# A change to a kernel

A Trainium2 kernel in raw Bass. Each change is traced through the code before it is run; then its result is given, and at the end why.

## The inputs

From the reference program:

~~~python
kernel_name = 'mk_seq_postln_d1_jaxref_r4_20a0b9'
_drawn_inputs = setup_inputs
def setup_inputs(seed: int=0):
    np.random.seed(seed)
    _w = jnp.asarray
    def _L0_attn_setup():
        import jax, jax.numpy as jnp
        import numpy as np
        HIDDEN = 512
        KEY = 512
        EPS = 1e-05
        key = jax.random.key(seed)
        k1, k2, k3 = jax.random.split(key, 3)
        B, S = (4, 512)
        x = jax.random.normal(k1, (B, S, HIDDEN), dtype=jnp.float32)
        bq = 1.0 / np.sqrt(HIDDEN)
        qkv = jax.random.uniform(k2, (HIDDEN, KEY * 3), minval=-bq, maxval=bq, dtype=jnp.float32)
        bo = 1.0 / np.sqrt(KEY)
        o_proj = jax.random.uniform(k3, (KEY, HIDDEN), minval=-bo, maxval=bo, dtype=jnp.float32)
        gamma = jnp.ones((HIDDEN,), dtype=jnp.float32)
        beta = jnp.zeros((HIDDEN,), dtype=jnp.float32)
        return {'x': x, 'qkv': qkv, 'o_proj': o_proj, 'gamma': gamma, 'beta': beta}
    _L0_attn_in = _L0_attn_setup()
    def _L0_ffn_setup():
        import jax, jax.numpy as jnp
        import numpy as np
        TOP_K = 2
        key = jax.random.key(seed)
        ks = jax.random.split(key, 5)
        B, S, D, INTER, E = (4, 512, 512, 512, 8)
        x = jax.random.normal(ks[0], (B, S, D), dtype=jnp.float32)
        w1 = jax.random.normal(ks[1], (INTER, D), dtype=jnp.float32) * (1.0 / np.sqrt(D))
        w3 = jax.random.normal(ks[2], (INTER, INTER), dtype=jnp.float32) * (1.0 / np.sqrt(INTER))
        w2 = jax.random.normal(ks[3], (D, INTER), dtype=jnp.float32) * (1.0 / np.sqrt(INTER))
        wr = jax.random.normal(ks[4], (E, D), dtype=jnp.float32) * (1.0 / np.sqrt(D))
        return {'x': x, 'w1': w1, 'w3': w3, 'w2': w2, 'wr': wr}
    _L0_ffn_in = _L0_ffn_setup()
    _d = {'L0_attn_x': _L0_attn_in['x'], 'L0_attn_qkv': _L0_attn_in['qkv'], 'L0_attn_o_proj': _L0_attn_in['o_proj'], 'L0_attn_gamma': _L0_attn_in['gamma'], 'L0_attn_beta': _L0_attn_in['beta'], 'L0_ffn_w1': _L0_ffn_in['w1'], 'L0_ffn_w3': _L0_ffn_in['w3'], 'L0_ffn_w2': _L0_ffn_in['w2'], 'L0_ffn_wr': _L0_ffn_in['wr']}
    _x0 = _d['L0_attn_x']
    _d['L0_attn_x'] = jax.random.normal(jax.random.fold_in(jax.random.key(seed), 1), (4, 2048, 512), dtype=_x0.dtype)
    del _x0
    return _d
def setup_inputs(seed=0):
    import zlib
    import numpy as np
    out = dict(_drawn_inputs(seed))
    spreads = {'L0_attn_gamma': (1.0, 0.6), 'L0_attn_beta': (0.0, 0.504)}
    factors = {'L0_attn_qkv': 3.067, 'L0_attn_o_proj': 2.912, 'L0_ffn_w1': 8.0, 'L0_ffn_wr': 8.0}
    for name, (base, spread) in spreads.items():
        noise = np.random.default_rng([zlib.crc32(name.encode()), seed]).standard_normal(out[name].shape)
        drawn = base * np.exp(spread * noise) if base else spread * noise
        out[name] = jnp.asarray(drawn.astype(out[name].dtype))
    for name, factor in factors.items():
        out[name] = (out[name] * factor).astype(out[name].dtype)
    return out
~~~

## The kernel

This version passes the check below. Parts that the changes do not touch are left out, as marked.

~~~python
from contextlib import ExitStack
import concourse.bass as bass
from concourse import mybir
from concourse.alu_op_type import AluOpType as ALU
F32 = mybir.dt.float32
F32R = mybir.dt.float32r
BF16 = mybir.dt.bfloat16
U32 = mybir.dt.uint32
ACT = mybir.ActivationFunctionType
AX = mybir.AxisListType
P = 128
D = 512
DC = D // P
EPS = 1e-5
MASKED = -3.0e38
E = 8
TOP_K = 2
DMA = 16
def attention_mlp(nc, x, wq_t, wk_t, wv_t, wo, gamma, beta, w1_t, w3_t, w2_t, wr_t, out):
    B, S = 4, x.shape[0] // 4
    TILES = S // P
    GROUP = 4
    GROUPS = TILES // GROUP
    SCALE = float(D) ** -0.5
    def chunks(t):
        return t // GROUP + 1
    def key_start(t, c):
        return GROUP * P * c - (P if c == chunks(t) - 1 and t % GROUP == 0 and t else 0)
    def width(t, c):
        return (key_start(t, c + 1) if c + 1 < chunks(t) else (t + 1) * P) - key_start(t, c)
    SLOTS = 4
    USES = TILES // SLOTS
    BEFORE = [sum(chunks(u) for u in range(t)) for t in range(TILES + 1)]
    CHUNKS = BEFORE[TILES]
    x1_scratch = nc.dram_tensor("x1_scratch", [B * S, D], F32, kind="Internal").ap()
    with ExitStack() as whole:
        def sb(name, shape, dt=F32, ctx=whole):
            return ctx.enter_context(nc.sbuf_tensor(name, shape, dt))
        def sem(name):
            return whole.enter_context(nc.semaphore(name))
        psum = whole.enter_context(nc.psum_tensor("psum", [P, 8, 512], F32))
        ident = sb("ident", [P, P])
        ident_bf = sb("ident_bf", [P, P], BF16)
        mask_bf = sb("mask_bf", [P, P], BF16)
        unused = sb("unused", [P, 1])
        minus_half = sb("minus_half", [P, 2])
# ... lines 47 to 88 left out
        ATTN = 6
        XBANK = 7
# ... lines 91 to 94 left out
        PARTS = (slice(0, 1), slice(1, DC))
# ... lines 96 to 107 left out
        g_projected = sem("g_projected")
        g_hi_ready = sem("g_hi_ready")
# ... lines 110 to 115 left out
        probs_ready = sem("probs_ready")
# ... lines 117 to 134 left out
        PAIRS = TILES // 2
        FIRST_PAIRS = 3
        PEELED = 2
        XUNITS = 4
        def turn_bank(n):
            return TURN0 + n % 2
        TURNS = []
        for t in range(TILES):
            if t < GROUP:
                TURNS.append(("v", t))
            if t % GROUP == GROUP - 1 and t + 1 < TILES:
                TURNS += [("v", t + 1 + j) for j in range(GROUP)]
            TURNS += [("p", t, c) for c in range(chunks(t))]
        def turn_use(t, c):
            return TURNS.index(("p", t, c))
        def v_use(tile):
            return TURNS.index(("v", tile))
        NG = B * S // (GROUP * P)
# ... lines 153 to 196 left out
        LOGIT = 4
        LOGIT_T = 5
        ACC = 7
        FINAL = 6
# ... lines 201 to 240 left out
        def fold_bank(n):
            return n if n < 7 else 3
        def h2_bank(n):
            return (n + 2) % 4
        def split_product(pe, bank, ws, w_lo, ms, m_lo_, first, last, n=512):
            o = psum[:, bank, 0:n]
            pe.matmul(o, ws, ms, start=first, stop=False, skip_group_check=True)
            pe.matmul(o, w_lo, ms, start=False, stop=False, skip_group_check=True)
            return pe.matmul(o, ws, m_lo_, start=False, stop=last, skip_group_check=True)
        block = whole.enter_context(nc.Block())
        start_at_one = [*out_stored, out_ready, shift_ready, xt_ready, affine_ready, probs_turned, pv_done, probs_ready, pt_ready,
                        attn_read, h2_ready, h1_hi_ready, h2_hi_ready, logits_copied]
        @block.sync
        def _(sp):
# ... lines 255 to 264 left out
            def store_x1(b, t):
                sp.wait_ge(x1_ready, b * TILES + t + 1)
                sp.dma_start(x1_scratch[bass.ds(b * S + t * P, P), :], tok[:, t % SLOTS, :]).then_inc(x1_stored[t % SLOTS], DMA)
            def store_out(b, t):
                sp.wait_ge(out_ready, 1 + b * TILES + t + 1)
                sp.dma_start(out[bass.ds(b * S + t * P, P), :], tok[:, t % SLOTS, :]).then_inc(out_stored[t % SLOTS], DMA)
            def tile(b, t, before=True):
                slot = t % SLOTS
                sp.wait_ge(out_stored[slot], 1 + (b * USES + t // SLOTS) * DMA)
                sp.dma_start(tok[:, slot, :], x[bass.ds(b * S + t * P, P), :]).then_inc(res_loaded[slot], DMA)
                if t >= 2:
                    store_x1(b, t - 2)
                elif before:
                    store_x1(b - 1, TILES + t - 2)
                if t >= 3:
                    store_out(b, t - 3)
                elif before:
                    store_out(b - 1, TILES + t - 3)
            for t in range(3):
                tile(0, t, before=False)
            with sp.Fori(0, B - 1) as b:
                for t in range(3, TILES):
# ... lines 287 to 311 left out
        def _(pool):
            pool.memset(ident[:], 0.0).then_inc(consts_memset, 1)
            pool.memset(ident_bf[:], 0.0).then_inc(consts_memset, 1)
            pool.memset(mask_bf[:], 0.0).then_inc(consts_memset, 1)
            pool.wait_ge(consts_memset, 3)
            for m in (ident, ident_bf):
                pool.affine_select(out=m[:], in_=m[:], compare_op=ALU.not_equal, fill=1.0, base=0,
                                   pattern=[[-1, P]], channel_multiplier=1).then_inc(consts_ready, 1)
            pool.affine_select(out=mask_bf[:], in_=mask_bf[:], compare_op=ALU.is_ge, fill=MASKED, base=0,
                               pattern=[[-1, P]], channel_multiplier=1).then_inc(consts_ready, 1)
            pool.memset(minus_half[:], -0.5).then_inc(small_consts_ready, 1)
# ... lines 323 to 325 left out
            def scale_and_shift(a, z, rooted, roots_before, done):
                o = slice(0, z - a)
                pool.tensor_tensor(var_eps[:, a:z], meanvar[:, a:z, 1], eps[:, o], ALU.add).then_inc(rooted, 1)
                pool.tensor_tensor(minus_mean[:, a:z], meanvar[:, a:z, 0], minus_one[:, o], ALU.mult).then_inc(rooted, 1)
                pool.wait_ge(rooted, roots_before + 2)
                pool.tensor_tensor(rstd[:, a:z], var_eps[:, a:z], minus_half[:, o], ALU.pow).then_inc(rooted, 1)
                pool.wait_ge(rooted, roots_before + 3)
                pool.tensor_tensor(shift[:, a:z], minus_mean[:, a:z], rstd[:, a:z], ALU.mult).then_inc(done, 1)
            def norm_x(b, pair):
                n = b * PAIRS + pair
                pool.wait_ge(x_variance, n + 1)
                scale_and_shift(2, 4, x_rstd, n * 3, x_shift)
            def norm_behind(b, t, a=0, z=2):
                n = b * TILES + t
                pool.wait_ge(variance_ready, n + 1)
                if z == 2:
                    pool.wait_ge(out_ready, 1 + n - 1)
                scale_and_shift(a, z, rstd_ready, n * 3, shift_ready)
            def tile(b, t, last=False, before=True):
                g, k = t // GROUP, t % GROUP
                pool.wait_ge(res_loaded[t % SLOTS], (b * USES + t // SLOTS + 1) * DMA)
# ... lines 347 to 362 left out
            def batch(b, last):
                for t in range(PEELED, TILES):
                    tile(b, t, last)
                if not last:
                    for t in range(PEELED):
                        tile(b + 1, t)
            for pair in range(FIRST_PAIRS):
                norm_x(0, pair)
            for t in range(PEELED):
                tile(0, t, before=False)
            with pool.Fori(0, B - 1) as b:
                batch(b, False)
            batch(B - 1, True)
            pool.wait_ge(scores_ready, B * CHUNKS)
            for buffer in (wr_s, gates_s, h2_hi, h2_lo):
# ... lines 378 to 386 left out
            pool.iota(expert_f[:], pattern=[[0, GROUP], [1, E]], base=0, channel_multiplier=0,
                      allow_small_or_imprecise_dtypes=True).then_inc(iota_ready, 1)
            pool.memset(euler[:], 2.718281828459045).then_inc(euler_ready, 1)
            pool.wait_ge(euler_ready, 1)
            norm_behind(B - 1, TILES - 1)
            def exp(i):
                pool.wait_ge(logits_shifted, i + 1)
                pool.tensor_tensor(expo[:], euler[:], shifted[:], ALU.pow).then_inc(exp_ready, 1)
# ... lines 395 to 401 left out
        def _(act):
            def weights_to_hi(pair, chunks_=range(DC)):
                for c in chunks_:
                    for i in (2 * pair, 2 * pair + 1):
                        act.wait_ge(weights_loaded[i][min(c, 1)], DMA)
                        act.activation(raw_hi[i][:, c, :], raw[i][:, c, :], ACT.Copy).then_inc(weights_hi, 1)
            def fold_to_hi(pair):
                for n in range(pair * DC, (pair + 1) * DC):
                    act.wait_ge(fold_done, n + 1)
                    act.activation((m_hi, wvo_hi)[pair][:, n % DC, :], psum[:, fold_bank(n), :], ACT.Copy).then_inc(fold_hi, 1)
            def load_x(b, pair):
                for slot in range(2):
                    act.dma_start(xin[:, slot, :], x[bass.ds(b * S + (2 * pair + slot) * P, P), :]).then_inc(x_loaded[slot], DMA)
            def turn_x(b, g, u, more=True):
                n = g * XUNITS + u
                act.wait_ge(xt_ready, 1 + b * (GROUPS * XUNITS) + n)
# ... lines 418 to 428 left out
            def project_g(b, g):
                for j in range(DC):
                    act.wait_ge(g_projected, b * (GROUPS * DC) + g * DC + j + 1)
                    act.activation(g_hi[:, j, :], psum[:, j, :], ACT.Copy).then_inc(g_hi_ready, 1)
            def normalise(slot, o, y):
                return act.activation(o, y, ACT.Identity, bias=shift[:, slot:slot + 1], scale=rstd[:, slot:slot + 1])
            def norm_x(b, pair):
                act.wait_ge(x_shift, b * PAIRS + pair + 1)
                normalise(2, xin[:, 0, :], xin[:, 0, :])
                normalise(3, xin[:, 1, :], xin[:, 1, :]).then_inc(x_normed, 1)
            def norm_behind(b, t, slots=(0, 1)):
                act.wait_ge(shift_ready, 1 + b * TILES + t + 1)
                if 0 in slots:
                    y = tok[:, t % SLOTS, :]
                    normalise(0, y, y).then_inc(x1_ready, 1)
                if 1 in slots:
                    slot = (t - 1) % SLOTS
                    act.wait_ge(x1_stored[slot], (b * USES + (t - 1) // SLOTS + 1) * DMA)
                    y = tok[:, slot, :]
                    normalise(1, y, y).then_inc(out_ready, 1)
            def project_v(b, tile):
                act.wait_ge(v_projected, b * TILES + tile + 1)
                act.activation(v_hi[:, tile, :], psum[:, turn_bank(v_use(tile)), :], ACT.Copy).then_inc(v_hi_ready, 1)
            def exp(b, t, c):
                if c == 0:
                    act.wait_ge(bias_ready, b * TILES + t + 1)
                w, at = width(t, c), key_start(t, c)
                if t:
                    overlap = [u for u in range(chunks(t - 1)) if key_start(t - 1, u) < at + w]
                    act.wait_ge(probs_turned, 1 + b * CHUNKS + BEFORE[t - 1] + overlap[-1] + 1)
                act.activation(probs[:, at:at + w], psum[:, c, 0:w], ACT.Exp, bias=bias[:, t % 2:t % 2 + 1],
                               scale=SCALE, accum_out=sums4[:, t % 2, c:c + 1]).then_inc(probs_ready, 1)
            def exp_first(b):
                act.wait_ge(bias_ready, (b + 1) * TILES + 1)
                act.wait_ge(probs_turned, 1 + b * CHUNKS + BEFORE[TILES - 1] + 1)
                w = width(0, 0)
                act.activation(probs[:, 0:w], psum[:, 0, 0:w], ACT.Exp, bias=bias[:, 0:1],
                               scale=SCALE, accum_out=sums4[:, 0, 0:1]).then_inc(probs_ready, 1)
            def turn_probs(b, t, c):
                n = BEFORE[t] + c
                act.wait_ge(probs_turned, 1 + b * CHUNKS + n + 1)
                act.wait_ge(pv_done, 1 + b * CHUNKS + max(n - 1, 0))
                w = width(t, c)
                act.activation(pt_hi[:, n % 2, 0:w], psum[:, turn_bank(turn_use(t, c)), 0:w], ACT.Copy).then_inc(pt_hi_ready, 1)
            def load_w13(j):
                for n in (j, j + 1):
                    w = (w1_t, w3_t)[n // DC]
                    act.dma_start(xin[:, n % 2, :], w[n % DC * P:(n % DC + 1) * P, :]).then_inc(w13_loaded[n % 2], DMA)
            def split_w13(j):
                for n in (j, j + 1):
                    act.wait_ge(w13_loaded[n % 2], (n // 2 + 1) * DMA)
                    act.activation((w1_hi, w3_hi)[n // DC][:, n % DC, :], xin[:, n % 2, :], ACT.Copy).then_inc(w13_hi, 1)
            def tile(b, t, last=False, before=True):
                g, k = t // GROUP, t % GROUP
                more = g + 1 < GROUPS
                n_next = chunks(t + 1) if t + 1 < TILES else 0
                turn_probs(b, t, 0)
                if more and k == 0:
                    turn_x(b, g + 1, 0)
                if chunks(t) > 1:
                    turn_probs(b, t, 1)
                if more and k == 0:
# ... lines 491 to 497 left out
                if more and k == 1:
                    norm_x(b, 2 * (g + 1) + 1)
                for c in range(max(chunks(t), n_next)):
                    if c >= 2 and c < chunks(t):
                        turn_probs(b, t, c)
                    if more and k == 2 and c == chunks(t) - 1:
                        turn_x(b, g + 1, 3, more=not (last and g + 2 == GROUPS))
                    if c < n_next:
# ... lines 506 to 549 left out
            def batch(b, last):
                for t in range(PEELED, TILES):
                    tile(b, t, last)
                if not last:
                    for t in range(PEELED):
                        tile(b + 1, t)
# ... lines 556 to 575 left out
            for t in range(PEELED):
                tile(0, t, before=False)
            with act.Fori(0, B - 1) as b:
                batch(b, False)
            batch(B - 1, True)
            def turn_x1(i, c):
                act.wait_ge(x1_turned, i * DC + c + 1)
                act.activation(x1t_hi[:, c, :], psum[:, c, :], ACT.Copy).then_inc(x1t_hi_ready, 1)
            def silu(bank, n, hi, done):
                act.activation(act_f[:, n % 2, :], psum[:, bank, :], ACT.Silu)
                act.activation(hi, psum[:, bank, :], ACT.Silu).then_inc(done, 1)
# ... lines 587 to 611 left out
            with act.Fori(0, NG - 1) as i:
                group(i, False)
            norm_behind(B, 0, (1,))
            group(NG - 1, True)
            act.wait_ge(acc_done, 1)
            act.activation(acc_sb[:], psum[:, ACC, :], ACT.Copy).then_inc(acc_copied, 1)
# ... lines 618 to 621 left out
        def _(dve):
            def carry_wait():
                dve.memset(unused[:], 0.0)
            def weights_to_lo(pair, chunks_=range(DC)):
                for c in chunks_:
                    for k in range(2):
                        i = 2 * pair + k
                        dve.wait_ge(weights_hi, pair * 2 * DC + 2 * c + k + 1)
                        dve.tensor_tensor(raw_lo[i][:, c, :], raw[i][:, c, :], raw_hi[i][:, c, :], ALU.subtract).then_inc(weights_split, 1)
            def fold_to_lo(pair):
                hi, lo = ((m_hi, m_lo), (wvo_hi, wvo_lo))[pair]
                for n in range(pair * DC, (pair + 1) * DC):
                    dve.wait_ge(fold_hi, n + 1)
                    dve.tensor_tensor(lo[:, n % DC, :], psum[:, fold_bank(n), :], hi[:, n % DC, :], ALU.subtract).then_inc(fold_split, 1)
            FIRST_OWN = FIRST_PAIRS + 1 + 8
            OWN = PAIRS + TILES + TILES * 3 + (TILES - GROUP)
            count, last_own = [0], [0]
            at_batch = [0]
            def mine(instruction):
                instruction.then_inc(own, 1)
                count[0] += 1
                dve.wait_ge(own, at_batch[0] * OWN + count[0])
            def statistics(rows_of, a, z, requested):
                for s in range(a, z):
                    done = dve.bn_stats(stats[:, s, :], rows_of(s))
                mine(done)
                carry_wait()
                for s in range(a, z):
                    done = dve.bn_aggr(meanvar[:, s, :], stats[:, s, :])
                done.then_inc(requested, 1)
            def norm_x(b, pair):
                for s in range(2):
                    dve.wait_ge(x_loaded[s], b * (TILES // 2 * DMA) + (pair + 1) * DMA)
                statistics(lambda s: xin[:, s - 2, :], 2, 4, x_variance)
            def split_x(b, g, u):
                at = (GROUP * g + 2 * (u // 2)) * P
                c = 2 * (u % 2)
                n = b * (GROUPS * XUNITS) + g * XUNITS + u + 1
                value = affine[:].rearrange("p (k n) -> p k n", k=2)
                dve.wait_ge(affine_ready, 1 + n)
                dve.tensor_copy(xt_hi[:, c:c + 2, at:at + 256], value).then_inc(xt_hi_ready, 1)
                dve.wait_ge(xt_hi_ready, n)
                dve.tensor_tensor(xt_lo[:, c:c + 2, at:at + 256], value, xt_hi[:, c:c + 2, at:at + 256],
                                  ALU.subtract).then_inc(xt_ready, 1)
            def split_g(b, g):
                for j in range(DC):
                    dve.wait_ge(g_hi_ready, b * (GROUPS * DC) + g * DC + j + 1)
                    dve.tensor_tensor(g_lo[:, j, :], psum[:, j, :], g_hi[:, j, :], ALU.subtract).then_inc(g_ready, 1)
            def split_v(b, tile):
                dve.wait_ge(v_hi_ready, b * TILES + tile + 1)
                dve.tensor_tensor(v_lo[:, tile, :], psum[:, turn_bank(v_use(tile)), :], v_hi[:, tile, :],
                                  ALU.subtract).then_inc(v_ready, 1)
            def split_probs(b, t, c):
                n, w = BEFORE[t] + c, width(t, c)
                dve.wait_ge(pt_hi_ready, b * CHUNKS + n + 1)
                dve.tensor_tensor(pt_lo[:, n % 2, 0:w], psum[:, turn_bank(turn_use(t, c)), 0:w],
                                  pt_hi[:, n % 2, 0:w], ALU.subtract).then_inc(pt_ready, 1)
            def chunk_max(b, t, c):
                dve.wait_ge(scores_ready, b * CHUNKS + BEFORE[t] + c + 1)
                return dve.tensor_reduce((rowmax if chunks(t) == 1 else rowmax4)[:, c:c + 1], psum[:, c, 0:width(t, c)], AX.X, ALU.max)
            def row_bias(b, t):
                mine(chunk_max(b, t, chunks(t) - 1))
                if chunks(t) > 1:
                    mine(dve.tensor_reduce(rowmax[:], rowmax4[:, 0:chunks(t)], AX.X, ALU.max))
                dve.tensor_scalar(bias[:, t % 2:t % 2 + 1], rowmax[:], -SCALE, None, ALU.mult).then_inc(bias_ready, 1)
            def row_sum(b, t):
                dve.wait_ge(probs_ready, 1 + b * CHUNKS + BEFORE[t + 1])
                mine(dve.tensor_reduce(rowsum[:], sums4[:, t % 2, 0:chunks(t)], AX.X, ALU.add))
                mine(dve.reciprocal(rinv[:, t % 2:t % 2 + 1], rowsum[:]))
            def residual(b, t):
                dve.wait_ge(pv_done, 1 + b * CHUNKS + BEFORE[t + 1])
                dve.wait_ge(res_doubled, b * TILES + t + 1)
                y = tok[:, t % SLOTS, :]
                dve.scalar_tensor_tensor(out=y, in0=psum[:, ATTN, :], scalar=rinv[:, t % 2:t % 2 + 1], in1=y,
                                         op0=ALU.mult, op1=ALU.add).then_inc(attn_read, 1)
            def norm_behind(b, t, a=0, z=2):
                if z == 2:
                    dve.wait_ge(shift_ready, 1 + b * TILES + t)
                    dve.wait_ge(x1_ready, b * TILES + t)
                if a == 0:
                    dve.wait_ge(attn_read, 1 + b * TILES + t + 1)
                statistics(lambda s: tok[:, (t - s) % SLOTS, :], a, z, variance_ready)
            def split_w13(j):
                for n in (j, j + 1):
                    dve.wait_ge(w13_hi, n + 1)
                    dve.tensor_tensor((w1_lo, w3_lo)[n // DC][:, n % DC, :], xin[:, n % 2, :], (w1_hi, w3_hi)[n // DC][:, n % DC, :],
                                      ALU.subtract).then_inc(w13_split, 1)
            def tile(b, t, last=False, before=True):
                g, k = t // GROUP, t % GROUP
                more = g + 1 < GROUPS
                if t:
                    residual(b, t - 1)
                if t + 1 < TILES:
                    for c in range(chunks(t + 1) - 1):
                        chunk_max(b, t + 1, c)
                split_probs(b, t, 0)
# ... lines 718 to 721 left out
                row_sum(b, t)
                if chunks(t) > 1:
                    split_probs(b, t, 1)
                if more and k == 0:
# ... lines 726 to 744 left out
                if t == TILES - 1 and not last:
                    split_x(b + 1, 0, 3)
                if chunks(t) > 2:
                    split_probs(b, t, 2)
                if t == TILES - 1 and not last:
                    split_g(b + 1, 0)
                if chunks(t) > 3:
                    split_probs(b, t, 3)
                if t == TILES - 1 and last:
# ... lines 754 to 760 left out
                if more and k == 0:
                    norm_x(b, 2 * (g + 1) + 1)
                if t == TILES - 2 and not last:
                    norm_x(b + 1, 1)
                from_tile = TILES - 1 - GROUP
                if last and from_tile <= t < TILES - 1:
                    split_w13(2 * (t - from_tile))
            def batch(b, last):
                at_batch[0] = b
                count[0] = FIRST_OWN
                for t in range(PEELED, TILES):
                    tile(b, t, last)
                if last:
                    residual(b, TILES - 1)
                    split_first_x1()
                    norm_behind(b, TILES - 1)
                    last_own[0] = count[0]
                else:
                    row_bias(b + 1, 0)
                    norm_x(b + 1, 2)
                    residual(b, TILES - 1)
                    split_v(b + 1, 0)
                    for t in range(PEELED):
                        tile(b + 1, t)
                    assert count[0] == FIRST_OWN + OWN
            def split_wr():
                dve.wait_ge(zeros_ready, 4)
                dve.wait_ge(wr_loaded, DMA)
                dve.tensor_copy(wr_s[:, :, 0:E], wr_raw[:]).then_inc(wr_hi, 1)
                dve.wait_ge(wr_hi, 1)
                dve.tensor_tensor(wr_s[:, :, E:2 * E], wr_raw[:], wr_s[:, :, 0:E], ALU.subtract).then_inc(wr_split, 1)
            def split_first_x1():
                for c in range(DC):
                    dve.wait_ge(x1t_hi_ready, c + 1)
                    dve.tensor_tensor(x1t_lo[:, c, :], psum[:, c, :], x1t_hi[:, c, :], ALU.subtract).then_inc(x1t_ready, 1)
            norm_x(0, 0)
            weights_to_lo(0, range(2))
            split_x(0, 0, 0)
            weights_to_lo(0, range(2, 3))
            split_x(0, 0, 1)
            weights_to_lo(0, range(3, DC))
            norm_x(0, 1)
            weights_to_lo(1, range(2))
            fold_to_lo(0)
            weights_to_lo(1, range(2, DC))
            split_x(0, 0, 2)
            split_x(0, 0, 3)
            fold_to_lo(1)
            norm_x(0, 2)
            split_g(0, 0)
            row_bias(0, 0)
            split_v(0, 0)
            for t in range(PEELED):
                tile(0, t, before=False)
            assert count[0] == FIRST_OWN
            with dve.Fori(0, B - 1) as b:
                batch(b, False)
            batch(B - 1, True)
            dve.wait_ge(iota_ready, 1)
            ROUTE = 15
            def group(i, last):
                count = [0]
                def mine(instruction):
                    instruction.then_inc(rown, 1)
                    count[0] += 1
                    dve.wait_ge(rown, i * ROUTE + count[0])
                def spread(a):
                    return a.unsqueeze(2).to_broadcast([P, GROUP, E])
                def split_x1(c):
                    dve.wait_ge(x1t_hi_ready, (i + 1) * DC + c + 1)
                    dve.tensor_tensor(x1t_lo[:, c, :], psum[:, c, :], x1t_hi[:, c, :], ALU.subtract).then_inc(x1t_ready, 1)
                def split_h2(n):
                    dve.wait_ge(h2_hi_ready, 1 + i * 4 + n + 1)
                    dve.tensor_tensor(h2_lo[:, n % 2, :], act_f[:, n % 2, :], h2_hi[:, n % 2, :], ALU.subtract).then_inc(h2_ready, 1)
                def split_h1(n):
                    dve.wait_ge(h1_hi_ready, 1 + i * 4 + n + 1)
                    dve.tensor_tensor(h1_lo[:, n, :], act_f[:, n % 2, :], h1_hi[:, n, :], ALU.subtract).then_inc(h1_ready, 1)
                dve.wait_ge(logits_product, i + 1)
                dve.tensor_copy(logits_t[:], psum[:, LOGIT, :]).then_inc(logits_copied, 1)
                split_h1(0)
                dve.wait_ge(logits_turned, i + 1)
                halves = psum[:, LOGIT_T, :].rearrange("p (t e) -> p t e", e=P)
                mine(dve.tensor_copy(logits[:], halves[:, :, 0:E]))
                mine(dve.tensor_tensor(logits[:], logits[:], halves[:, :, E:2 * E], ALU.add))
                mine(dve.tensor_reduce(lmax[:], logits[:], AX.X, ALU.max))
                dve.tensor_tensor(shifted[:], logits[:], spread(lmax[:]), ALU.subtract).then_inc(logits_shifted, 1)
                split_h1(1)
                split_h1(2)
                dve.wait_ge(exp_ready, i + 1)
                mine(dve.tensor_reduce(esum[:], expo[:], AX.X, ALU.add))
                mine(dve.reciprocal(erec[:], esum[:]))
                mine(dve.tensor_tensor(route[:], expo[:], spread(erec[:]), ALU.mult))
                carry_wait()
                for t in range(GROUP):
                    largest = dve.max(best[:, t, :], route[:, t, :])
                mine(largest)
                carry_wait()
                for t in range(GROUP):
                    at = dve.max_index(best_at[:, t, :], best[:, t, :], route[:, t, :])
                mine(at)
                split_h1(3)
                mine(dve.tensor_copy(best_at_f[:], best_at[:]))
                for k in range(TOP_K):
                    one_hot = dve.tensor_tensor(chosen[:, k], expert_f[:], best_at_f[:, :, k:k + 1].to_broadcast([P, GROUP, E]), ALU.is_equal)
                mine(one_hot)
                mine(dve.tensor_tensor(picked[:], chosen[:, 0], chosen[:, 1], ALU.add))
                mine(dve.tensor_tensor(kept[:], route[:], picked[:], ALU.mult))
                mine(dve.tensor_reduce(ksum[:], kept[:], AX.X, ALU.add))
                mine(dve.reciprocal(krec[:], ksum[:]))
                dve.wait_ge(gated, i * 4 + 1)
                mine(dve.tensor_tensor(gate_f[:], kept[:], spread(krec[:]), ALU.mult))
                assert count[0] == ROUTE, count[0]
                dve.tensor_copy(gates_s[:, :, 0:E], gate_f[:]).then_inc(gates_ready, 1)
                dve.wait_ge(gates_ready, 2 * i + 1)
                dve.tensor_tensor(gates_s[:, :, E:2 * E], gate_f[:], gates_s[:, :, 0:E], ALU.subtract).then_inc(gates_ready, 1)
                if not last:
                    split_x1(0)
                    split_x1(1)
                for n in range(GROUP):
                    if n == 3 and not last:
                        split_x1(2)
                        split_x1(3)
                    split_h2(n)
            with dve.Fori(0, NG - 1) as i:
                group(i, False)
            at_batch[0], count[0] = B - 1, last_own[0]
            norm_behind(B, 0, 1, 2)
            group(NG - 1, True)
            dve.wait_ge(rows_loaded, DMA)
            dve.wait_ge(rows_product, 1)
            done = NG * ROUTE
            dve.tensor_tensor(rows[:], rows[:], psum[0:E, FINAL, :], ALU.add).then_inc(rown, 1)
            dve.wait_ge(rown, done + 1)
            dve.bn_stats(rstats[:], rows[:]).then_inc(rown, 1)
            dve.wait_ge(rown, done + 2)
            dve.bn_aggr(rmeanvar[:], rstats[:]).then_inc(rown, 1)
            dve.wait_ge(rown, done + 3)
            dve.tensor_scalar(rvar_eps[:], rmeanvar[:, 1:2], EPS, None, ALU.add).then_inc(rows_variance, 1)
            dve.wait_ge(rows_rstd, 1)
            dve.tensor_scalar(rows_out[:], rows[:], rmeanvar[:, 0:1], rrstd[:], ALU.subtract, ALU.mult).then_inc(rows_ready, 1)
        @block.tensor
        def _(pe):
            def fold_weights(pair, chunks_):
                a, w = 2 * pair, 2 * pair + 1
                for c in chunks_:
                    pe.wait_ge(weights_split, pair * 2 * DC + 2 * c + 2)
                    for n in range(DC):
                        if pair == 1 and c == 0 and n == DC - 1:
                            pe.wait_ge(fold_split, DC)
                        rows_at = slice(n * P, (n + 1) * P)
                        last = split_product(pe, fold_bank(pair * DC + n), raw_hi[a][:, c, rows_at], raw_lo[a][:, c, rows_at],
                                             raw_hi[w][:, c, :], raw_lo[w][:, c, :], c == 0, c == DC - 1)
                        if c == DC - 1:
                            last.then_inc(fold_done, 1)
            def turn_x(b, g, u):
                n = g * XUNITS + u
                if u % 2 == 0:
                    pe.wait_ge(x_normed, b * (TILES // 2) + n // 2 + 1)
                pe.wait_ge(affine_ready, 1 + b * (GROUPS * XUNITS) + n)
                for k in range(2):
                    c = 2 * (u % 2) + k
                    for tile in range(2):
                        at = 256 * k + P * tile
                        last = pe.transpose(psum[:, XBANK, at:at + P], xin[:, tile, c * P:(c + 1) * P], ident[:])
                last.then_inc(x_turned, 1)
            def project_g(b, g, first=False):
                pe.wait_ge(probs_ready, 1 + b * CHUNKS + BEFORE[GROUP * g])
                at = slice(GROUP * g * P, GROUP * (g + 1) * P)
                for half in range(2):
                    pe.wait_ge(xt_ready, 1 + b * (GROUPS * XUNITS) + g * XUNITS + 3 + half)
                    for j in range(DC):
                        if first and half == 0 and j in (0, DC - 1):
                            pe.wait_ge(fold_split, (1 if j == 0 else 2) * DC)
                        cols = slice(j * P, (j + 1) * P)
                        for c in (2 * half, 2 * half + 1):
                            last = split_product(pe, j, m_hi[:, c, cols], m_lo[:, c, cols],
                                                 xt_hi[:, c, at], xt_lo[:, c, at], c == 0, c == DC - 1)
                        if half == 1:
                            last.then_inc(g_projected, 1)
            def project_v(b, tile):
                n = v_use(tile)
                free_turn_bank(b, n)
                at = slice(tile * P, (tile + 1) * P)
                for c in range(DC):
                    last = split_product(pe, turn_bank(n), xt_hi[:, c, at], xt_lo[:, c, at],
                                         wvo_hi[:, c, :], wvo_lo[:, c, :], c == 0, c == DC - 1)
                last.then_inc(v_projected, 1)
            def free_turn_bank(b, n):
                if n < 2:
                    pe.wait_ge(pt_ready, 1 + b * CHUNKS)
                elif TURNS[n - 2][0] == "v":
                    pe.wait_ge(v_ready, b * TILES + TURNS[n - 2][1] + 1)
                else:
                    _, t, c = TURNS[n - 2]
                    pe.wait_ge(pt_ready, 1 + b * CHUNKS + BEFORE[t] + c + 1)
            def score(b, t, c):
                pe.wait_ge(probs_ready, 1 + b * CHUNKS + (min(BEFORE[t - 1] + c + 1, BEFORE[t]) if t else 0))
                w = width(t, c)
                q = slice(t % GROUP * P, (t % GROUP + 1) * P)
                keys = slice(key_start(t, c), key_start(t, c) + w)
                for k in range(DC):
                    if c == 0 and t % GROUP == 0:
                        pe.wait_ge(g_ready, b * (GROUPS * DC) + (t // GROUP) * DC + k + 1)
                    last = split_product(pe, c, g_hi[:, k, q], g_lo[:, k, q], xt_hi[:, k, keys], xt_lo[:, k, keys],
                                         k == 0, k == DC - 1, w)
                    if k == 0 and c == chunks(t) - 1:
                        pe.matmul(psum[:, c, w - P:w], ident_bf[:], mask_bf[:], start=False, stop=False, skip_group_check=True)
                last.then_inc(scores_ready, 1)
            def turn_probs(b, t, c):
                n = turn_use(t, c)
                pe.wait_ge(probs_ready, 1 + b * CHUNKS + BEFORE[t] + c + 1)
                free_turn_bank(b, n)
                for k in range(width(t, c) // P):
                    last = pe.transpose(psum[:, turn_bank(n), k * P:(k + 1) * P],
                                        probs[:, key_start(t, c) + k * P:key_start(t, c) + (k + 1) * P], ident[:])
                last.then_inc(probs_turned, 1)
            def attend(b, t, c):
                n = BEFORE[t] + c
                if c == 0:
                    pe.wait_ge(attn_read, 1 + b * TILES + t)
                    if t < GROUP or t % GROUP == 0:
                        pe.wait_ge(v_ready, b * TILES + (t + 1 if t < GROUP else t + GROUP))
                pe.wait_ge(pt_ready, 1 + b * CHUNKS + n + 1)
                blocks = width(t, c) // P
                for k in range(blocks):
                    at = slice(k * P, (k + 1) * P)
                    key = key_start(t, c) // P + k
                    last = split_product(pe, ATTN, pt_hi[:, n % 2, at], pt_lo[:, n % 2, at], v_hi[:, key, :], v_lo[:, key, :],
                                         key == 0, c == chunks(t) - 1 and k == blocks - 1)
                last.then_inc(pv_done, 1)
            def tile(b, t, last=False, before=True):
                g, k = t // GROUP, t % GROUP
                more = g + 1 < GROUPS
                if t + 1 < TILES:
                    for c in range(chunks(t + 1) - 1):
                        score(b, t + 1, c)
                turn_probs(b, t, 0)
                if more and k == 0:
                    turn_x(b, g + 1, 0)
                if t + 1 < TILES:
                    score(b, t + 1, chunks(t + 1) - 1)
                if more and k == 0:
                    turn_x(b, g + 1, 1)
                if more and k == 2:
                    turn_x(b, g + 1, 2)
                if t == TILES - 2 and not last:
                    turn_x(b + 1, 0, 0)
                if t == TILES - 1 and not last:
                    turn_x(b + 1, 0, 2)
                if t + 1 < GROUP:
                    project_v(b, t + 1)
                for c in range(chunks(t)):
                    if c + 1 < chunks(t):
                        turn_probs(b, t, c + 1)
                    if more and k == 2 and c == chunks(t) - 1:
                        turn_x(b, g + 1, 3)
                    if c == 1 and t == TILES - 2 and not last:
                        turn_x(b + 1, 0, 1)
                    if c == 1 and t == TILES - 1 and not last:
                        turn_x(b + 1, 0, 3)
                    attend(b, t, c)
                    if c == 1 and t == TILES - 1 and not last:
                        project_g(b + 1, 0)
                    if c == 2 and t == TILES - 1 and not last:
                        score(b + 1, 0, 0)
                if more and k == 2:
                    project_v(b, GROUP * (g + 1))
                    project_g(b, g + 1)
                    for j in range(1, GROUP):
                        project_v(b, GROUP * (g + 1) + j)
            def batch(b, last):
                for t in range(PEELED, TILES):
                    tile(b, t, last)
                if not last:
                    project_v(b + 1, 0)
                    for t in range(PEELED):
                        tile(b + 1, t)
            pe.wait_ge(consts_ready, 3)
            turn_x(0, 0, 0)
            fold_weights(0, range(1))
            turn_x(0, 0, 1)
            fold_weights(0, range(1, DC))
            turn_x(0, 0, 2)
            fold_weights(1, range(1))
            turn_x(0, 0, 3)
            fold_weights(1, range(1, DC))
            project_g(0, 0, first=True)
            score(0, 0, 0)
            project_v(0, 0)
            for t in range(PEELED):
                tile(0, t, before=False)
            with pe.Fori(0, B - 1) as b:
                batch(b, False)
            batch(B - 1, True)
            def turn_x1(slot, c):
                for t in range(GROUP):
                    last = pe.transpose(psum[:, c, t * P:(t + 1) * P], x1_in[:, slot, t, c * P:(c + 1) * P], ident[:])
                last.then_inc(x1_turned, 1)
            def gate(i, n, before=False):
                if n == 0:
                    pe.wait_ge(gates_ready, 2 * i + 2)
                pe.wait_ge(h2_ready, 1 + i * 4 + (0 if before else n + 1))
                pe.matmul(psum[:, ACC, :], gates_s[:, n, :], h2_hi[:, n % 2, :], start=False, stop=False, skip_group_check=True)
                pe.matmul(psum[:, ACC, :], gates_s[:, n, :], h2_lo[:, n % 2, :], start=False, stop=False, skip_group_check=True).then_inc(gated, 1)
            def group(i, last_group, parity):
                pe.wait_ge(logits_copied, 1 + i)
                for c in range(DC):
                    pe.wait_ge(x1t_ready, i * DC + c + 1)
                    pe.matmul(psum[:, LOGIT, :], wr_s[:, c, :], x1t_hi[:, c, :], start=(c == 0), stop=False)
                    last = pe.matmul(psum[:, LOGIT, :], wr_s[:, c, :], x1t_lo[:, c, :], start=False, stop=(c == DC - 1))
                last.then_inc(logits_product, 1)
                for n in range(DC):
                    if n < 2:
                        pe.wait_ge(h2_hi_ready, 1 + i * 4 - 1 + n)
                    cols = slice(n * P, (n + 1) * P)
                    for c in range(DC):
                        last = split_product(pe, n, w1_hi[:, c, cols], w1_lo[:, c, cols], x1t_hi[:, c, :], x1t_lo[:, c, :], c == 0, c == DC - 1)
                    last.then_inc(h1_product, 1)
                    if n == 0:
                        gate(i, 3, before=True)
                        pe.wait_ge(logits_copied, 1 + i + 1)
                        for t in range(GROUP):
                            last = pe.transpose(psum[:, LOGIT_T, t * P:(t + 1) * P], logits_t[:, t * P:(t + 1) * P], ident[:])
                        last.then_inc(logits_turned, 1)
                if not last_group:
                    pe.wait_ge(x1_loaded[1 - parity], loads(parity))
                    for c in range(2):
                        pe.wait_ge(h1_hi_ready, 1 + i * 4 + c + 1)
                        turn_x1(1 - parity, c)
                for n in range(GROUP):
                    if n == 0:
                        pe.wait_ge(h1_hi_ready, 1 + i * 4 + 3)
                    if n == 2 and not last_group:
                        pe.wait_ge(x1t_ready, (i + 1) * DC + 2)
                    at = slice(n * P, (n + 1) * P)
                    for c in range(DC):
                        if n == 0:
                            pe.wait_ge(h1_ready, i * 4 + c + 1)
                        if n >= 2 and c == 1:
                            gate(i, n - 2)
                        last = split_product(pe, h2_bank(n), h1_hi[:, c, at], h1_lo[:, c, at], w3_hi[:, c, :], w3_lo[:, c, :], c == 0, c == DC - 1)
                    last.then_inc(h2_product, 1)
                    if n == 2 and not last_group:
                        for c in (2, 3):
                            pe.wait_ge(h2_hi_ready, 1 + i * 4 + c - 1)
                            turn_x1(1 - parity, c)
                gate(i, 2)
            pe.wait_ge(x1_loaded[0], DMA)
            pe.wait_ge(probs_ready, 1 + B * CHUNKS)
            for c in range(DC):
                turn_x1(0, c)
            pe.wait_ge(zeros_ready, 4)
            pe.matmul(psum[:, ACC, :], gates_s[:, 0, :], h2_hi[:, 0, :], start=True, stop=False, skip_group_check=True)
            pe.wait_ge(fold_ready, 1)
            pe.wait_ge(wr_split, 1)
            pe.wait_ge(w13_split, 2 * DC)
            with pe.Fori(0, NG // 2 - 1) as h:
                for parity in range(2):
                    def loads(parity_):
                        return h * DMA + (1 + parity_) * DMA
                    group(2 * h + parity, False, parity)
            def loads(parity_):
                return (NG // 2) * DMA
            group(NG - 2, False, 0)
            group(NG - 1, True, 1)
            gate(NG - 1, 3)
            pe.drain().then_inc(acc_done, 1)
            pe.wait_ge(acc_copied, 1)
            pe.wait_ge(h2_hi_ready, 1 + NG * 4)
            for c in range(DC):
                pe.matmul(psum[:, c, 0:P], acc_sb[:, c * P:(c + 1) * P], fold_rows[:], start=True, stop=True).then_inc(acc_turned, 1)
            pe.wait_ge(w2_loaded, DMA)
            for c in range(DC):
                pe.wait_ge(acc_t_ready, c + 1)
                last = pe.matmul(psum[:, FINAL, :], acc_t[:, c, :], w2_sb[:, c, :], start=(c == 0), stop=(c == DC - 1))
            last.then_inc(rows_product, 1)
def kernel(L0_attn_x, L0_attn_qkv, L0_attn_o_proj, L0_attn_gamma, L0_attn_beta, L0_ffn_w1, L0_ffn_w3, L0_ffn_w2, L0_ffn_wr):
    import numpy as np
    import concourse.bacc as bacc
    from concourse.bass_utils import run_bass_kernel_spmd
    x = np.asarray(L0_attn_x)
    qkv = np.asarray(L0_attn_qkv)
    arrays = {
        "x": x.reshape(-1, D),
        "wq_t": qkv[:, 0:D].T,
        "wk_t": qkv[:, D:2 * D].T,
        "wv_t": qkv[:, 2 * D:3 * D].T,
        "wo": np.asarray(L0_attn_o_proj),
        "gamma": np.asarray(L0_attn_gamma).reshape(DC, P).T,
        "beta": np.asarray(L0_attn_beta).reshape(DC, P).T,
        "w1_t": np.asarray(L0_ffn_w1).T,
        "w3_t": np.asarray(L0_ffn_w3).T,
        "w2_t": np.asarray(L0_ffn_w2).T,
        "wr_t": np.asarray(L0_ffn_wr).T,
    }
    arrays = {f"in_{k}": np.ascontiguousarray(a) for k, a in arrays.items()}
    nc = bacc.Bacc("TRN2", target_bir_lowering=False, num_devices=1)
    args = [nc.dram_tensor(k, a.shape, mybir.dt.from_np(a.dtype), kind="ExternalInput").ap() for k, a in arrays.items()]
    out = nc.dram_tensor("out_dram", arrays["in_x"].shape, F32, kind="ExternalOutput").ap()
    attention_mlp(nc, *args, out)
    r = run_bass_kernel_spmd(nc, [arrays], core_ids=[0])
    return r.results[0]["out_dram"].reshape(x.shape)
~~~

## The check

Each version is built for the chip and then run in the instruction-level simulator with its race detector on. The run must end, and the outputs must be finite and agree with the reference within bounds. A version can fail by a data race, a semaphore race, a deadlock, NaN or inf, wrong values, a read of memory that it has not written, or a refusal by the build. The simulator fills memory that was never written with NaN and refuses most reads of bytes that still belong to an earlier tile.

## Change 1, to the kernel above

~~~diff
--- before.py
+++ after.py
@@ -958,13 +958,14 @@
                 w = width(t, c)
                 q = slice(t % GROUP * P, (t % GROUP + 1) * P)
                 keys = slice(key_start(t, c), key_start(t, c) + w)
+                diagonal = c == chunks(t) - 1
                 for k in range(DC):
                     if c == 0 and t % GROUP == 0:
                         pe.wait_ge(g_ready, b * (GROUPS * DC) + (t // GROUP) * DC + k + 1)
+                    if diagonal and k == 0:
+                        pe.matmul(psum[:, c, w - P:w], ident_bf[:], mask_bf[:], start=True, stop=False, skip_group_check=True)
                     last = split_product(pe, c, g_hi[:, k, q], g_lo[:, k, q], xt_hi[:, k, keys], xt_lo[:, k, keys],
-                                         k == 0, k == DC - 1, w)
-                    if k == 0 and c == chunks(t) - 1:
-                        pe.matmul(psum[:, c, w - P:w], ident_bf[:], mask_bf[:], start=False, stop=False, skip_group_check=True)
+                                         k == 0 and not diagonal, k == DC - 1, w)
                 last.then_inc(scores_ready, 1)
             def turn_probs(b, t, c):
                 n = turn_use(t, c)
~~~

### Trace

1. The single hunk is in `score`. It adds `diagonal = c == chunks(t) - 1`. The mask matmul `psum[:, c, w - P:w]` moves from after the first `split_product` (k = 0) to before it, and its flag changes from `start=False` to `start=True`. The `start` argument of `split_product` becomes `k == 0 and not diagonal`. It touches PSUM banks 0 to 3, `ident_bf` and `mask_bf`; no semaphore or wait changes.

2. Shapes: S = 2048, TILES = 16, GROUPS = 4. For t = 0, c = 0, w = 128, so the mask covers columns 0:128, the whole product. For t = 4, `chunks` = 2 and `key_start(4, 1)` = 512 - 128 = 384, so w = 640 - 384 = 256 and the mask covers 128:256. For t = 7, c = 1, w = 512 and the mask covers 384:512. For t = 15, c = 3, w = 512, again 384:512. Every slice stays in one 2 KiB bank, since `psum` is `[P, 8, 512]` in F32.

3. Do columns 0:w-P, which the starting matmul does not write, pick up old data? At t = 7, c = 1 the bank still holds the scores of t = 6, with their bits set. The next write of columns 0:384 is `pe.matmul(o, ws, ms, start=first, ...)` with `first` false. The Trainium skill's PSUM page states that a `first_mm` matmul clears the bits of the whole 2 KiB bank on every quadrant it writes, whichever bytes it writes. The mask output has 128 partitions, so all four quadrants are cleared. Columns 0:384 therefore have clear bits and are overwritten; columns 384:512 have set bits and receive an add onto the mask. The second and third matmuls of k = 0, and those of k = 1 to 3, add everywhere.

4. Could the clearing destroy an open group in the same bank? Within `score(b, t, c)` only bank c is used, and the mask matmul is first in it. The preceding chunk's product is in bank c - 1 and is finished. Attention accumulates in bank 6 (`ATTN`), x turns in bank 7. The clear reaches neither. For chunks that are not diagonal, `k == 0 and not diagonal` stays true, so those still start their own group.

5. Is the first write to bank c still behind its readers? The entry wait on `probs_ready` counts the exp of the previous tile. For t = 7, c = 1 it asks for 1 + b * CHUNKS + min(BEFORE[6] + 2, BEFORE[7]), which is both chunks of t = 6. That exp follows `bias_ready`, which follows the `chunk_max` reads, so the DVE reads are covered too.

6. At a group start the banks held g. For t = 0, c = 0, the `g_ready` wait for k = 0 is printed above the moved matmul, so `split_g` has read bank 0. For t = 4, c = 0 is not diagonal, and its four trips wait for all four `g_ready` counts; the mask in bank 1 at c = 1 comes after them. The same holds for t = 8 (bank 2) and t = 12 (bank 3). For the next batch, `score(b + 1, 0, 0)` has the same `g_ready` wait before the mask.

7. Are the operands written? `pe.wait_ge(consts_ready, 3)` opens the tensor stream, and the three `affine_select` calls each increment it. Both operands are BF16 in SBUF with an F32 output, as before. `skip_group_check=True` is on the mask and on each matmul of `split_product`. No operand form is new.

8. Values: column j of row p holds 0 where p - j >= 0, else about -3e38, finite in BF16. Identity times mask adds only zeros to it. Unmasked entries become 0 plus the scores. Masked entries stay near -3e38, because the scores are far below its rounding step; exp then gives 0. The diagonal entry is unmasked in every row, so the maximum is ordinary and no NaN arises.

9. Readers take `psum[:, c, 0:w]` after `scores_ready`, which is still attached to the last product matmul. PE matmuls complete in program order, so that increment covers the mask too. Columns past w are never read.

10. Forecast: no fault found. The riskiest access is the non-starting write of columns 0:w-P after a start that covers only 128 columns; it is closed by the bank-wide clear that `start=True` brings to bank c on all quadrants. The version should pass.

Verdict before the run: it passes the check (chance of passing: 91 in 100).

### Result

The version passed the check. It also gave the right result on a Trainium2 chip.

## Why change 1 passed

A near version failed with a data race:

~~~text
PsumBankConflict: PSUM bank conflict (core 0): Activation READ(psum) and the earlier PE WRITE(psum) both use PSUM bank 0, partitions 0-31, and nothing orders them: the earlier instruction is PE instruction #161 and engine Activation is only synchronized with PE instructions through #142.
Prior Instruction I-4806 :  PE Matmult wait:S[probs_ready]>=1 out=[dt.float32@psum_set:[[4096, 128], [1, 128]]] in=[dt.bfloat16@mask_bf_set:[[128, 128], [1, 128]], dt.bfloat16@ident_bf_set:[[128, 128], [1, 128]]] start_tensor_calc=True stop_tensor_calc=False tile_size=(128, 128) tile_position=(0, 0) 
[cut]
~~~

From that version to this one:

~~~diff
--- before.py
+++ after.py
@@ -960,9 +960,9 @@
                 keys = slice(key_start(t, c), key_start(t, c) + w)
                 diagonal = c == chunks(t) - 1
-                if diagonal:
-                    pe.matmul(psum[:, c, w - P:w], ident_bf[:], mask_bf[:], start=True, stop=False, skip_group_check=True)
                 for k in range(DC):
                     if c == 0 and t % GROUP == 0:
                         pe.wait_ge(g_ready, b * (GROUPS * DC) + (t // GROUP) * DC + k + 1)
+                    if diagonal and k == 0:
+                        pe.matmul(psum[:, c, w - P:w], ident_bf[:], mask_bf[:], start=True, stop=False, skip_group_check=True)
                     last = split_product(pe, c, g_hi[:, k, q], g_lo[:, k, q], xt_hi[:, k, keys], xt_lo[:, k, keys],
                                          k == 0 and not diagonal, k == DC - 1, w)
~~~

The weak place is the first mask write of a batch, `score(b, 0, 0)`. Bank 0 then still holds the g product, which `project_g` on the scalar engine copies and `split_g` subtracts. The entry wait does not cover those readers: at b = 0, t = 0 it is `probs_ready` >= 1, and `probs_ready` is in `start_at_one`. Only `pe.wait_ge(g_ready, ...)` covers them: `g_ready` is raised by `split_g`, which waits on `g_hi_ready`, raised by the copy. The change puts the starting mask matmul after that wait.

The near version issued it before the loop. Its message shows exactly that matmul, `ident_bf` and `mask_bf`, 128 columns, `wait:S[probs_ready]>=1`, unordered with an Activation read of bank 0. The reader is likely the `project_g` copy; the message names only the engine. Only t = 0 is exposed, since it alone has c = 0 diagonal with `t % GROUP == 0`; at t = 4, 8 and 12 the c = 0 product has made the four waits first.

The flags hold by the PSUM page: a `first_mm` matmul clears the whole 2 KiB bank on the quadrants it writes. So at w = 256 to 512 the unstarted product overwrites columns 0:w-P and adds onto the mask in the last 128. The chip run gave the right result too.

The trace in hindsight. Step 6 decided it: it placed the `g_ready` wait above the moved matmul for bank 0, which the near version's message bears out, and it covered t = 4, 8 and 12, which follows from the printed code. Step 3 closed the flag change with the bank-wide clear; the passing simulator run and the right chip result agree with it. The widths, banks and wait counts recount correctly. None of the deciding lines was left out.

To carry over. When a matmul with `start=True` is moved to the front of an accumulation group, check that it stands behind every wait that frees the bank from its former readers, including waits placed inside the loop. Check also that its clear reaches all columns and quadrants that the following unstarted matmuls write.
